# A change to a kernel

A Trainium2 kernel in raw Bass for eight cores. Each change is traced through the code before it is run; then its result is given, and at the end why.

## The inputs

From the reference program:

~~~python
kernel_name = 'mk_sandwich_d1_jaxref_2048_504ff4'
def setup_inputs(seed: int = 0):
    np.random.seed(seed)
    _w = jnp.asarray
    def _L0_attn_setup():
        import jax, jax.numpy as jnp
        import numpy as np
        NUM_HEADS = 16
        def _l2_normalize_complex(z):
            n = jnp.sqrt(jnp.sum(jnp.abs(z) ** 2, axis=-1, keepdims=True))
            return z / n
        key = jax.random.key(seed)
        k1, k2, k3, k4 = jax.random.split(key, 4)
        B, S, D = (4, 4096, 2048)
        scale = 1.0 / np.sqrt(D)
        return {'x': jax.random.normal(k1, (B, S, D), dtype=jnp.float32), 'W_q': jax.random.normal(k2, (D, D), dtype=jnp.float32) * scale, 'W_kv': jax.random.normal(k3, (D, D), dtype=jnp.float32) * scale, 'W_o': jax.random.normal(k4, (D, D), dtype=jnp.float32) * scale}
    _L0_attn_in = _L0_attn_setup()
    def _L0_ffn_setup():
        import jax, jax.numpy as jnp
        import numpy as np
        K = 2
        SCALING = 16.0 / 16.0
        key = jax.random.key(seed)
        ks = jax.random.split(key, 7)
        B, T, D, O, E, R = (2, 4096, 2048, 2048, 8, 16)
        return {'x': jax.random.normal(ks[0], (B, T, D), dtype=jnp.float32), 'W': jax.random.normal(ks[1], (O, D), dtype=jnp.float32) * (1.0 / np.sqrt(D)), 'b': jax.random.normal(ks[2], (O,), dtype=jnp.float32) * 0.02, 'lora_A': jax.random.normal(ks[3], (E, R, D), dtype=jnp.float32) * (1.0 / np.sqrt(D)), 'lora_B': jax.random.normal(ks[4], (E, O, R), dtype=jnp.float32) * 0.02, 'gate_w': jax.random.normal(ks[5], (E, D), dtype=jnp.float32) * 0.02, 'gate_b': jax.random.normal(ks[6], (E,), dtype=jnp.float32) * 0.02}
    _L0_ffn_in = _L0_ffn_setup()
    _d = {
        "L0_attn_x": _L0_attn_in["x"],
        "L0_attn_W_q": _L0_attn_in["W_q"],
        "L0_attn_W_kv": _L0_attn_in["W_kv"],
        "L0_attn_W_o": _L0_attn_in["W_o"],
        "L0_ffn_W": _L0_ffn_in["W"],
        "L0_ffn_b": _L0_ffn_in["b"],
        "L0_ffn_lora_A": _L0_ffn_in["lora_A"],
        "L0_ffn_lora_B": _L0_ffn_in["lora_B"],
        "L0_ffn_gate_w": _L0_ffn_in["gate_w"],
        "L0_ffn_gate_b": _L0_ffn_in["gate_b"],
    }
    _x0 = _d["L0_attn_x"]
    _d["L0_attn_x"] = jax.random.normal(jax.random.fold_in(jax.random.key(seed), 1), (8, 2048, 2048), dtype=_x0.dtype)
    del _x0
    return _d
~~~

## The kernel

This version passes the check below. Parts that the changes do not touch are left out, as marked.

~~~python
import numpy as np
import ml_dtypes
import concourse.bass as bass
import concourse.mybir as mybir
from concourse.bass_utils import run_bass_kernel_spmd
F32 = mybir.dt.float32
BF16 = mybir.dt.bfloat16
AF = mybir.ActivationFunctionType
ALU = mybir.AluOpType
D = 2048
S = 2048
NT = 16
HD = 128
NCH = 16
NSET = 16
EPS = 1e-5
NCORES = 8
BF = ml_dtypes.bfloat16
def _host_consts():
    j = np.arange(HD)
    f = np.arange(64)
    ang = 2.0 * np.pi * (np.outer(f, j) % HD) / HD
    alt = np.where(j % 2 == 0, 1.0, -1.0)
    fwd = np.zeros((HD, HD))
    fwd[:64] = np.cos(ang) / 8.0
    fwd[64:] = -np.sin(ang) / 8.0
    fwd[0] = (1.0 + alt) / 16.0
    fwd[64] = (1.0 - alt) / 16.0
    inv = np.zeros((HD, HD))
    inv[:, :64] = np.cos(ang).T / 128.0
    inv[:, 64:] = -np.sin(ang).T / 128.0
    inv[:, 0] = (1.0 + alt) / 256.0
    inv[:, 64] = (1.0 - alt) / 256.0
    bones = np.zeros((HD, HD))
    bones[:64, :64] = 1.0
    bones[64:, 64:] = 1.0
    sgn = -np.ones((HD, 1), dtype=np.float32)
    sgn[0] = 1.0
    sgn[64] = 1.0
    return dict(phit=np.ascontiguousarray(fwd.T).astype(BF), psi=inv.astype(BF),
                bones=bones.astype(BF), ident=np.eye(HD).astype(BF), sgn=sgn)
def slot_of(s, b):
    return 2 * b + s if s < 2 else 8 + 4 * (s - 2) + b
SLOTS = [(i % 2, i // 2) for i in range(8)] + [(s, b) for s in range(2, NSET) for b in range(4)]
LAST = len(SLOTS) - 1
NPART = [8, 8, 8, 4]
def fold_w_at(s, a):
    if s < 3:
        return 8 * s + 4 * a
    if s < 11:
        return 24 + 16 * (s - 3) + 4 * a
    return 152 + 8 * (s - 11) + 4 * a
def fold_o_at(h):
    return 24 + 16 * (h // 2) + 8 + 4 * (h % 2)
FIRST_FOLDS = [4, 5, 6, 7, 0, 1, 2, 3, 4, 5, 6, 7, 4, 5, 6, 7]
NFOLD = 192
def fold_bank(n):
    return FIRST_FOLDS[n] if n < 16 else 4 + n % 3
def fold_before(n):
    for m in range(n - 1, -1, -1):
        if fold_bank(m) == fold_bank(n):
            return m
    return None
def by_dve(n):
    return n < 24 and n % 2 == 1
def copied_act(n):
    return n // 2 + 1 if n < 24 else n - 11
def copied_dve(n):
    return (n + 1) // 2
def raw_slot_w(s, a):
    return 2 * s + a if s < 2 else a
def raw_count_w(s):
    return 1 if s < 2 else s
def ybank(t, nn):
    return 2 * ((2 * t + nn // 2) % 3) + nn % 2
def fbank(t, nn):
    return 2 * ((2 * (NT + t) + nn // 2) % 3) + nn % 2
def build_nc():
    nc = bass.Bass("TRN2", target_bir_lowering=False,
                   dynamic_dma_scratch_size=16384)
    xt_d = nc.dram_tensor("xt", [4, 128, 8192], F32, kind="ExternalInput")
    x_d = nc.dram_tensor("x", [S, D], F32, kind="ExternalInput")
    wq_d = nc.dram_tensor("wq", [D, D], F32, kind="ExternalInput")
    wkv_d = nc.dram_tensor("wkv", [D, D], F32, kind="ExternalInput")
    wot_d = nc.dram_tensor("wot", [D, D], F32, kind="ExternalInput")
    wt_d = nc.dram_tensor("wt", [D, D], F32, kind="ExternalInput")
    agw_d = nc.dram_tensor("agw", [128, NCH * 136], F32, kind="ExternalInput")
    bbt_d = nc.dram_tensor("bbt", [128, D], F32, kind="ExternalInput")
    bias_d = nc.dram_tensor("bias", [128, D], F32, kind="ExternalInput")
    gb_d = nc.dram_tensor("gb", [128, 8], F32, kind="ExternalInput")
    phit_d = nc.dram_tensor("phit", [HD, HD], BF16, kind="ExternalInput")
    psi_d = nc.dram_tensor("psi", [HD, HD], BF16, kind="ExternalInput")
    bones_d = nc.dram_tensor("bones", [HD, HD], BF16, kind="ExternalInput")
    ident_d = nc.dram_tensor("ident", [HD, HD], BF16, kind="ExternalInput")
    sgn_d = nc.dram_tensor("sgn", [HD, 1], F32, kind="ExternalInput")
    x1s_d = nc.dram_tensor("x1s", [S, D], BF16, kind="Internal")
    wos_d = nc.dram_tensor("wos", [128, 4 * 8192], BF16, kind="Internal")
    out_d = nc.dram_tensor("out", [S, D], F32, kind="ExternalOutput")
    XT = nc.alloc_sbuf_tensor("XT", [128, 32768], BF16)
    VH = nc.alloc_sbuf_tensor("VH", [128, 32768], BF16)
    WK = nc.alloc_sbuf_tensor("WK", [128, 39936], BF16)
    XTF = XT.bitcast(F32)
    WKF = WK.bitcast(F32)
    PHIT = nc.alloc_sbuf_tensor("PHIT", [HD, HD], BF16)
    PSI = nc.alloc_sbuf_tensor("PSI", [HD, HD], BF16)
    BONES = nc.alloc_sbuf_tensor("BONES", [HD, HD], BF16)
    IDENT = nc.alloc_sbuf_tensor("IDENT", [HD, HD], BF16)
    SM = nc.alloc_sbuf_tensor("SM", [128, 144], F32)
    RAW = [WK[:, i * 2048:(i + 1) * 2048] for i in range(4)]
    WF = [WK[:, 8192 + i * 4096:8192 + (i + 1) * 4096] for i in range(3)]
    KT = WK[:, 20480:24576]
    QT = WK[:, 24576:28672]
    KT2 = VH[:, 10 * 2048:12 * 2048]
    KC = WK[:, 28672:32768]
    SQ2 = [WK[:, 32768 + i * 1536:32768 + i * 1536 + 1024] for i in range(2)]
    SQS = [WK[:, 33792 + i * 1536:33792 + i * 1536 + 512] for i in range(2)]
    LNT = [WKF[:, 17920 + i * 512:17920 + (i + 1) * 512] for i in range(2)]
    INV = [WK[:, 37888 + i * 512:37888 + (i + 1) * 512] for i in range(2)]
    T1A = VH[:, 14 * 2048:16 * 2048]
    T1B = WK[:, 0:4096]
    STG = [VH[:, 12 * 2048:13 * 2048], VH[:, 13 * 2048:14 * 2048]]
    AGW = WK[:, 28672:30848]
    BBT = WK[:, 30848:32896]
    X = [WK[:, 32896:34944], WK[:, 34944:36992]]
    XN = WK[:, 36992:39040]
    XAS = [WK[:, 39040 + i * 128:39040 + (i + 1) * 128] for i in range(2)]
    XAST = [WK[:, 39296 + i * 128:39296 + (i + 1) * 128] for i in range(2)]
    BIAS = XTF[:, 2048:4096]
    X1R = [XT[:, 8192 + i * 2048:8192 + (i + 1) * 2048] for i in range(3)]
    Y = [XTF[:, 7168 + i * 2048:7168 + (i + 1) * 2048] for i in range(3)]
    def wchunk(c, lo, hi):
        base = WK if c < 14 else XT
        off = c * 2048 if c < 14 else (c - 14) * 2048
        return base[:, off + lo:off + hi]
    SGN = SM[:, 0:1]
    EPSC = SM[:, 1:2]
    ZERO = SM[:, 2:3]
    SUM = [SM[:, 3 + i:4 + i] for i in range(2)]
    NMEAN = [SM[:, 5 + i:6 + i] for i in range(2)]
    ST = SM[:, 8:32]
    MV = SM[:, 32:34]
    LV = SM[:, 34:35]
    RS = SM[:, 35:36]
    NMR = SM[:, 36:37]
# ... lines 145 to 148 left out
    GBB = SM[:, 72:80]
    LG = SM[:, 80:88]
    M8 = SM[:, 88:96]
    EX = SM[:, 96:104]
    W8 = SM[:, 104:112]
    NM1 = SM[:, 112:113]
    GS = SM[:, 113:114]
    GR = SM[:, 114:115]
    PS = nc.alloc_psum_tensor("PS", [128, 4096], F32)
    PSB = PS.bitcast(BF16)
    def bank(b, lo=0, hi=512):
        return PS[:, b * 512 + lo:b * 512 + hi]
    def spec(s):
        if s == 2:
            return KT2
        return KT if s % 2 == 0 else QT
    def spec_block(s, b):
        return spec(s).rearrange("p (r t) -> p r t", r=2)[:, :, b * 512:(b + 1) * 512]
    def sem(name):
        return nc.alloc_semaphore(name)
    d_phit, d_bones, d_sgn = sem("d_phit"), sem("d_bones"), sem("d_sgn")
    d_psi, d_ident, d_gb = sem("d_psi"), sem("d_ident"), sem("d_gb")
    d_raw = [sem("d_raw%d" % i) for i in range(4)]
    d_xt = [[sem("d_xt%d_%d" % (b, k)) for k in range(NPART[b])] for b in range(4)]
    d_stg = [[sem("d_stg%d%d" % (i, r)) for r in range(2)] for i in range(2)]
    d_wo = [sem("d_wo%d" % i) for i in range(4)]
    d_x = [sem("d_x%d" % i) for i in range(2)]
    d_w = [sem("d_w%d" % i) for i in range(16)]
    d_agw, d_bbt, d_bias = sem("d_agw"), sem("d_bbt"), sem("d_bias")
    d_x1s = [sem("d_x1s%d" % i) for i in range(2)]
    d_x1r = [sem("d_x1r%d" % i) for i in range(3)]
    d_out = [sem("d_out%d" % i) for i in range(3)]
    d_fin = [sem("d_fin%d" % i) for i in range(4)]
    folded = sem("pe_folded")
    projected = sem("pe_projected")
    normed = sem("pe_normed")
    multiplied = sem("pe_multiplied")
    headed = sem("pe_headed")
    turned = sem("pe_turned")
    transposed = sem("pe_transposed")
    fed = sem("pe_fed")
    summed = sem("act_summed")
    copied_a = sem("act_copied")
    evacuated = sem("act_evacuated")
    logged = sem("act_logged")
    inverted = sem("act_inverted")
    rstd_y = sem("act_rstd_y")
    rstd_x = sem("act_rstd_x")
    rstd_f = sem("act_rstd_f")
    exped = sem("act_exped")
    xnt_copied = sem("act_xnt_copied")
    turned_out = sem("act_turned_out")
    shifted = sem("act_shifted")
    eps_set = sem("dve_eps_set")
    centered = sem("dve_centered")
    copied_d = sem("dve_copied")
    squared = sem("dve_squared")
    scaled = sem("dve_scaled")
    scanned = sem("dve_scanned")
    qt_used = sem("dve_qt_used")
    vh_made = sem("dve_vh_made")
    var_y = sem("dve_var_y")
    x1_half = sem("dve_x1_half")
    var_x = sem("dve_var_x")
    xn_made = sem("dve_xn_made")
    maxed = sem("dve_maxed")
    gated = sem("dve_gated")
    added = sem("dve_added")
    var_f = sem("dve_var_f")
    nmr_made = sem("dve_nmr_made")
    finished = sem("dve_finished")
    def gpsimd_program(e):
        def load_w(s, a):
            i = raw_slot_w(s, a)
            if s == 2:
                e.wait_ge(folded, fold_w_at(0, a) + 4)
            elif s > 2:
                e.wait_ge(folded, fold_w_at(s - 1, a) + 4)
            src = wkv_d if s % 2 == 0 else wq_d
            h = 2 * (s // 2) + a
            e.dma_start(RAW[i], src.ap()[h * 128:(h + 1) * 128, :]).then_inc(d_raw[i], 16)
        def load_o(h):
            i = 2 + h % 2
            e.wait_ge(folded, fold_w_at(1, h) + 4 if h < 2 else fold_o_at(h - 2) + 4)
            e.dma_start(RAW[i], wot_d.ap()[h * 128:(h + 1) * 128, :]).then_inc(d_raw[i], 16)
        def load_xt(b):
            w = 8192 // NPART[b]
            for k in range(NPART[b]):
                e.dma_start(XT[:, b * 8192 + k * w:b * 8192 + (k + 1) * w],
                            xt_d.ap()[b, :, k * w:(k + 1) * w]).then_inc(d_xt[b][k], 16)
        for s in range(2):
            for a in range(2):
# ... lines 241 to 256 left out
        e.wait_ge(vh_made, 16)
        e.wait_ge(projected, LAST + 1)
        e.wait_ge(normed, LAST + 1)
        e.wait_ge(inverted, LAST + 1)
        for t in range(2):
            e.dma_start(X[t], x_d.ap()[t * 128:(t + 1) * 128, :]).then_inc(d_x[t], 16)
        for t in range(1, NT):
            if t < 15:
                e.dma_start(wchunk(t - 1, 0, 2048),
                            wt_d.ap()[(t - 1) * 128:t * 128, :]).then_inc(d_w[t - 1], 16)
            if t == 14:
                e.dma_start(AGW, agw_d.ap()).then_inc(d_agw, 16)
            if t == 15:
                e.dma_start(BBT, bbt_d.ap()).then_inc(d_bbt, 16)
                e.wait_ge(multiplied, 4 * 15 + 1)
                for c in (14, 15):
                    e.dma_start(wchunk(c, 0, 2048),
                                wt_d.ap()[c * 128:(c + 1) * 128, :]).then_inc(d_w[c], 16)
            if t + 1 < NT:
                u = t + 1
                e.wait_ge(d_x1s[u % 2], 16 * (u // 2))
                e.wait_ge(xn_made, u - 1)
                e.dma_start(X[u % 2], x_d.ap()[u * 128:(u + 1) * 128, :]).then_inc(d_x[u % 2], 16)
    def sync_program(e):
        e.dma_start(PHIT[:, :], phit_d.ap()).then_inc(d_phit, 16)
        e.dma_start(BONES[:, :], bones_d.ap()).then_inc(d_bones, 16)
        e.wait_ge(d_xt[0][NPART[0] - 1], 16)
        e.dma_start(SGN, sgn_d.ap()).then_inc(d_sgn, 16)
        e.dma_start(PSI[:, :], psi_d.ap()).then_inc(d_psi, 16)
        e.dma_start(IDENT[:, :], ident_d.ap()).then_inc(d_ident, 16)
        e.dma_start(GBB, gb_d.ap()).then_inc(d_gb, 16)
        for h in range(16):
            p, a = h // 2, h % 2
            e.wait_ge(copied_a, copied_act(fold_o_at(h) + 3))
            dst = wos_d.ap().rearrange("q (n c i) -> q n c i", n=4, c=16)
            src = STG[a].rearrange("q (n i) -> q n i", n=4)
            for r in range(2):
                e.dma_start(dst[a * 64:(a + 1) * 64, :, 2 * p + r, :],
                            src[r * 64:(r + 1) * 64]).then_inc(d_stg[a][r], 16)
        for a in range(2):
            for r in range(2):
                e.wait_ge(d_stg[a][r], 16 * 8)
        for nn in range(4):
            e.wait_ge(projected, slot_of(15, nn) + 1)
            e.dma_start(XT[:, nn * 8192:(nn + 1) * 8192],
                        wos_d.ap()[:, nn * 8192:(nn + 1) * 8192]).then_inc(d_wo[nn], 16)
        def load_x1(t):
            e.wait_ge(d_x1s[t % 2], 16 * (t // 2 + 1))
            if t >= 3:
                e.wait_ge(finished, t - 2)
            e.dma_start(X1R[t % 3], x1s_d.ap()[t * 128:(t + 1) * 128, :]).then_inc(d_x1r[t % 3], 16)
        for t in range(NT):
            if t == 15:
                e.wait_ge(multiplied, 4 * 15 + 1)
                e.dma_start(BIAS, bias_d.ap()).then_inc(d_bias, 16)
                e.wait_ge(multiplied, 4 * 15 + 2)
                for k in range(3):
                    load_x1(k)
            e.wait_ge(x1_half, 2 * t + 2)
            e.dma_start(x1s_d.ap()[t * 128:(t + 1) * 128, :], X[t % 2]).then_inc(d_x1s[t % 2], 16)
        for t in range(NT - 1):
            e.wait_ge(finished, t + 1)
            e.dma_start(out_d.ap()[t * 128:(t + 1) * 128, :], Y[t % 3]).then_inc(d_out[t % 3], 16)
            if t + 3 < NT:
                load_x1(t + 3)
        for ch in range(4):
            cs = slice(ch * 512, (ch + 1) * 512)
            e.wait_ge(finished, 16 + ch)
            e.dma_start(out_d.ap()[15 * 128:16 * 128, cs], Y[0][:, cs]).then_inc(d_fin[ch], 16)
        for k in range(3):
            e.wait_ge(d_out[k], 16 * 5)
        for ch in range(4):
            e.wait_ge(d_fin[ch], 16)
    def scalar_program(e):
        def sum_raw(s, a):
            i = raw_slot_w(s, a)
            e.wait_ge(d_raw[i], 16 * raw_count_w(s))
            k = 2 * s + a
            e.activation(RAW[i], RAW[i], AF.Identity, accum_out=SUM[k % 2]).then_inc(summed, 1)
        def copy_w(s, a, g):
            n = fold_w_at(s, a) + g
            e.wait_ge(folded, n + 1)
            if s >= 3 and g == 0:
                e.wait_ge(projected, slot_of(s - 3, 3) + 1)
            src = bank(fold_bank(n)).rearrange("p (c r f) -> p c r f", c=4, r=2)
            dst = WF[s % 3].rearrange("p (c r a f) -> p c r a f", c=16, r=2, a=2)[:, 4 * g:4 * g + 4, :, a, :]
            e.activation(dst, src, AF.Identity).then_inc(copied_a, 1)
        def copy_o(h, nn):
            n = fold_o_at(h) + nn
            e.wait_ge(folded, n + 1)
            if h >= 2 and nn == 0:
                for r in range(2):
                    e.wait_ge(d_stg[h % 2][r], 16 * (h // 2))
            e.activation(STG[h % 2][:, nn * 512:(nn + 1) * 512], bank(fold_bank(n)),
                         AF.Identity).then_inc(copied_a, 1)
        def evacuate(i):
            s, b = SLOTS[i]
            bk = 2 * (i % 2)
            e.wait_ge(projected, i + 1)
            if b == 0 and s >= 4 and s % 2 == 0:
                e.wait_ge(scanned, s // 2)
            if b == 0 and s >= 3 and s % 2 == 1:
                e.wait_ge(qt_used, s // 2)
            e.activation(spec_block(s, b), PS[:, bk * 512:(bk + 2) * 512].rearrange("p (r t) -> p r t", r=2),
                         AF.Identity).then_inc(evacuated, 1)
        def invert(i):
            e.wait_ge(normed, i + 1)
            e.activation(LNT[i % 2], bank(7), AF.Ln).then_inc(logged, 1)
            e.drain()
            if i >= 2:
                e.wait_ge(scaled, i - 1)
            e.activation(INV[i % 2], LNT[i % 2], AF.Exp, scale=-0.5).then_inc(inverted, 1)
# ... lines 369 to 398 left out
        for i, (s, b) in enumerate(SLOTS):
# ... lines 400 to 403 left out
            if b >= 2 and s <= 9:
# ... lines 405 to 411 left out
                copy_o(h, 3)
            elif fold and i == 8:
                copy_w(s + 1, b, 0)
                sum_raw(s + 1, 1)
# ... lines 416 to 418 left out
                copy_w(s + 1, b, 3)
            elif fold:
                copy_w(s + 1, b, 0)
                copy_w(s + 1, b, 1)
# ... lines 423 to 426 left out
                copy_w(s + 1, b, 3)
            else:
                if b == 3 and s + 2 < NSET:
                    sum_raw(s + 2, 0)
                invert(i - 1)
        evacuate(LAST)
        invert(LAST)
        def copy_xnt(t):
            for half in range(2):
                e.wait_ge(transposed, 2 * t + half + 1)
                dst = VH.rearrange("p (c n) -> p c n", c=16)[:, 8 * half:8 * half + 8, t * 128:(t + 1) * 128]
                src = PSB[:, (6 + half) * 1024:(7 + half) * 1024].rearrange("p (c n) -> p c n", c=8)
                e.activation(dst, src, AF.Identity).then_inc(xnt_copied, 1)
        for t in range(NT):
            e.wait_ge(var_y, t + 1)
            e.activation(LV, MV[:, 1:2], AF.Ln, bias=EPSC)
            e.drain()
            e.activation(RS, LV, AF.Exp, scale=-0.5).then_inc(rstd_y, 1)
            e.wait_ge(var_x, t + 1)
            e.activation(LV3, MV3[:, 1:2], AF.Ln, bias=EPSC)
            e.drain()
            e.activation(RS3, LV3, AF.Exp, scale=-0.5).then_inc(rstd_x, 1)
            if t < 15:
                copy_xnt(t)
        def gate(t):
            e.wait_ge(maxed, t + 1)
            e.activation(EX, LG, AF.Exp, bias=NM1).then_inc(exped, 1)
        def turn(t):
            e.wait_ge(turned, t + 1)
            if t >= 2:
                e.wait_ge(fed, 4 * (t - 2) + 4)
            e.activation(XAST[t % 2], PSB[:, 7 * 1024:7 * 1024 + 128], AF.Identity).then_inc(turned_out, 1)
        def rstd(t):
            e.wait_ge(var_f, t + 1)
            e.activation(LV, MV[:, 1:2], AF.Ln, bias=EPSC)
            e.drain()
            e.activation(RS, LV, AF.Exp, scale=-0.5).then_inc(rstd_f, 1)
        gate(0)
        turn(0)
        copy_xnt(15)
        for t in range(NT):
            if t + 1 < NT:
                gate(t + 1)
                turn(t + 1)
            rstd(t)
        e.wait_ge(nmr_made, 1)
        e.wait_ge(d_x1r[0], 16 * 6)
        for ch in range(1, 4):
            cs = slice(ch * 512, (ch + 1) * 512)
            e.activation(X1R[0][:, cs], X1R[0][:, cs], AF.Identity, bias=NMR).then_inc(shifted, 1)
    def vector_program(e):
        def center(s, a):
            i = raw_slot_w(s, a)
            k = 2 * s + a
            e.wait_ge(summed, k + 1)
            e.tensor_scalar_mul(NMEAN[k % 2], SUM[k % 2], -1.0 / D)
            e.drain()
            e.tensor_scalar(RAW[i], RAW[i], NMEAN[k % 2], None, ALU.add).then_inc(centered, 1)
        def copy_w(s, a, g):
            n = fold_w_at(s, a) + g
            e.wait_ge(folded, n + 1)
            src = bank(fold_bank(n)).rearrange("p (c r f) -> p c r f", c=4, r=2)
            dst = WF[s % 3].rearrange("p (c r a f) -> p c r a f", c=16, r=2, a=2)[:, 4 * g:4 * g + 4, :, a, :]
            e.tensor_copy(dst, src).then_inc(copied_d, 1)
        def square(i):
            s, b = SLOTS[i]
            src = spec_block(s, b)
            sq = SQ2[i % 2]
            e.wait_ge(evacuated, i + 1)
            if i >= 2:
                e.wait_ge(normed, i - 1)
            e.tensor_mul(sq.rearrange("p (r t) -> p r t", r=2), src, src)
            e.drain()
            e.tensor_add(SQS[i % 2], sq[:, 0:512], sq[:, 512:1024]).then_inc(squared, 1)
        def normalize(i):
            t = spec_block(*SLOTS[i])
            inv = INV[i % 2][:, None, :].broadcast_to([128, 2, 512])
            e.wait_ge(inverted, i + 1)
            e.tensor_mul(t, t, inv).then_inc(scaled, 1)
            e.drain()
        def scan(p, r):
            part = slice(r * 2048, (r + 1) * 2048)
            op = e.tensor_tensor_scan(KC[:, part], spec(2 * p)[:, part], ZERO.broadcast_to([128, 2048]),
                                      0.0, ALU.add, ALU.add)
            if r == 1:
                op.then_inc(scanned, 1)
                e.drain()
        def product_re(p):
# ... lines 515 to 525 left out
            e.drain()
            e.tensor_add(VH[:, 2 * p * 2048:(2 * p + 1) * 2048], lo, hi).then_inc(vh_made, 1)
            e.drain()
        def product_im(p):
            t1 = T1A if p < 7 else T1B
            lo, hi = t1[:, 0:2048], t1[:, 2048:4096]
            e.tensor_mul(lo, QT[:, 0:2048], KC[:, 2048:4096])
            e.tensor_mul(hi, QT[:, 2048:4096], KC[:, 0:2048]).then_inc(qt_used, 1)
            e.drain()
            e.tensor_add(VH[:, (2 * p + 1) * 2048:(2 * p + 2) * 2048], lo, hi).then_inc(vh_made, 1)
            e.drain()
        e.memset(ZERO, 0.0)
# ... lines 538 to 565 left out
        for i, (s, b) in enumerate(SLOTS):
# ... lines 567 to 586 left out
            elif b == 1:
                product_re(s // 2 - 1)
            elif b == 2:
                product_im(s // 2 - 1)
        square(LAST)
        normalize(LAST - 1)
        normalize(LAST)
        product_re(7)
        product_im(7)
        for t in range(NT):
            x = X[t % 2]
            for nn in range(4):
                e.wait_ge(multiplied, 4 * t + nn + 1)
                e.bn_stats(ST[:, 6 * nn:6 * nn + 6], bank(ybank(t, nn)))
            e.drain()
            e.bn_aggr(MV, ST).then_inc(var_y, 1)
            e.wait_ge(rstd_y, t + 1)
            e.scalar_tensor_tensor(NMR, MV[:, 0:1], -1.0, RS, ALU.mult, ALU.mult)
            e.drain()
            e.wait_ge(d_x[t % 2], 16 * (t // 2 + 1))
            e.tensor_scalar(x, x, NMR, None, ALU.add)
            e.drain()
            for half in range(2):
                b0 = ybank(t, 2 * half)
                hs = slice(half * 1024, (half + 1) * 1024)
                e.scalar_tensor_tensor(x[:, hs], PS[:, b0 * 512:(b0 + 2) * 512], RS, x[:, hs],
                                       ALU.mult, ALU.add).then_inc(x1_half, 1)
            e.drain()
            for ch in range(4):
                e.bn_stats(ST3[:, 6 * ch:6 * ch + 6], x[:, ch * 512:(ch + 1) * 512])
            e.drain()
            e.bn_aggr(MV3, ST3).then_inc(var_x, 1)
            e.wait_ge(rstd_x, t + 1)
            if t >= 1:
                e.wait_ge(transposed, 2 * t)
            e.tensor_scalar(XN, x, MV3[:, 0:1], RS3, ALU.subtract, ALU.mult).then_inc(xn_made, 1)
        def gate(t):
            e.wait_ge(headed, t + 1)
            if t == 0:
                e.wait_ge(d_gb, 16)
            e.tensor_add(LG, bank(6, 128, 136), GBB)
            e.drain()
            e.max(M8, LG)
            e.drain()
            e.tensor_scalar_mul(NM1, M8[:, 0:1], -1.0).then_inc(maxed, 1)
            e.wait_ge(exped, t + 1)
            e.scalar_tensor_tensor(W8, LG, M8[:, 1:2], EX, ALU.is_ge, ALU.mult, accum_out=GS)
            e.drain()
            e.reciprocal(GR, GS)
            e.drain()
            if t >= 2:
                e.wait_ge(turned, t - 1)
            e.scalar_tensor_tensor(XAS[t % 2].rearrange("p (a b) -> p a b", a=8),
                                   bank(6, 0, 128).rearrange("p (a b) -> p a b", a=8), GR,
                                   W8[:, :, None].broadcast_to([128, 8, 16]), ALU.mult,
                                   ALU.mult).then_inc(gated, 1)
        def add_bias(t, half):
            b0 = fbank(t, 2 * half)
            y = Y[t % 3][:, half * 1024:(half + 1) * 1024]
            e.wait_ge(fed, 4 * t + 2 * half + 2)
            if t == 0:
                e.wait_ge(d_bias, 16)
            if t >= 3:
                e.wait_ge(d_out[t % 3], 16 * (t // 3))
            e.tensor_add(y, PS[:, b0 * 512:(b0 + 2) * 512],
                         BIAS[:, half * 1024:(half + 1) * 1024]).then_inc(added, 1)
            e.drain()
            for k in range(2):
                ch = 2 * half + k
                e.bn_stats(ST[:, 6 * ch:6 * ch + 6], y[:, k * 512:(k + 1) * 512])
        def finish(t):
            y, x1 = Y[t % 3], X1R[t % 3]
            e.drain()
            e.bn_aggr(MV, ST).then_inc(var_f, 1)
            e.wait_ge(rstd_f, t + 1)
            e.scalar_tensor_tensor(NMR, MV[:, 0:1], -1.0, RS, ALU.mult, ALU.mult)
            e.drain()
            e.wait_ge(d_x1r[t % 3], 16 * (t // 3 + 1))
            e.tensor_scalar(x1, x1, NMR, None, ALU.add)
            e.drain()
            e.scalar_tensor_tensor(y, y, RS, x1, ALU.mult, ALU.add).then_inc(finished, 1)
# ... lines 668 to 675 left out
        for ch in (2, 3):
            cs = slice(ch * 512, (ch + 1) * 512)
            e.wait_ge(fed, 4 * 15 + ch + 1)
            e.tensor_add(y[:, cs], bank(fbank(15, ch)), BIAS[:, cs])
            e.drain()
# ... lines 681 to 694 left out
    def tensor_program(e):
        def free_fold_bank(n):
            m = fold_before(n)
            if m is None:
                return
            if by_dve(m):
                e.wait_ge(copied_d, copied_dve(m))
            else:
                e.wait_ge(copied_a, copied_act(m))
        def fold_w(s, a, g):
            n = fold_w_at(s, a) + g
            i = raw_slot_w(s, a)
            b = fold_bank(n)
            if g == 0:
                e.wait_ge(centered, 2 * s + a + 1)
            free_fold_bank(n)
            for k in range(4):
                c = 4 * g + k
                op = e.matmul(bank(b, k * 128, (k + 1) * 128), RAW[i][:, c * 128:(c + 1) * 128],
                              PHIT[:, :], start=True, stop=True)
            op.then_inc(folded, 1)
        def fold_o(h, nn):
            n = fold_o_at(h) + nn
            i = 2 + h % 2
            if nn == 0:
                e.wait_ge(d_raw[i], 16 * (2 + h // 2))
            if h == 0 and nn == 0:
                e.wait_ge(d_psi, 16)
            free_fold_bank(n)
            e.matmul(bank(fold_bank(n)), PSI[:, :], RAW[i][:, nn * 512:(nn + 1) * 512],
                     start=True, stop=True).then_inc(folded, 1)
        def spin(b, count):
            for _ in range(count):
                e.matmul(bank(b, 0, 128), PHIT[:, :], PHIT[:, :], start=True, stop=True)
        def project(i, r, c):
            s, b = SLOTS[i]
            op = e.matmul(bank(2 * (i % 2) + r), WF[s % 3][:, c * 256 + r * 128:c * 256 + (r + 1) * 128],
                          XT[:, b * 8192 + c * 512:b * 8192 + (c + 1) * 512],
                          start=(c == 0), stop=(c == NCH - 1))
            if (r, c) == (1, NCH - 1):
                op.then_inc(projected, 1)
        def begin_slot(i):
            s, b = SLOTS[i]
            if b == 0:
                n = fold_w_at(s, 1) + 3
                if by_dve(n):
                    e.wait_ge(copied_a, copied_act(n - 1))
                    e.wait_ge(copied_d, copied_dve(n))
                else:
                    e.wait_ge(copied_a, copied_act(n))
            if i >= 2:
                e.wait_ge(evacuated, i - 1)
        def part(i, k):
            b = SLOTS[i][1]
            m = NCH // NPART[b]
            if k == 0:
                begin_slot(i)
            if i % 2 == 0:
                e.wait_ge(d_xt[b][k], 16)
            for c in range(k * m, (k + 1) * m):
                for r in range(2):
                    project(i, r, c)
        def norm(i):
            e.wait_ge(squared, i + 1)
            if i == 0:
                e.wait_ge(d_bones, 16)
                e.wait_ge(copied_d, copied_dve(15))
            else:
                e.wait_ge(logged, i)
            e.matmul(bank(7), BONES[:, :], SQS[i % 2], start=True, stop=True).then_inc(normed, 1)
        e.wait_ge(d_phit, 16)
        spin(0, 128)
# ... lines 767 to 799 left out
        for i, (s, b) in enumerate(SLOTS):
# ... lines 801 to 803 left out
            fold = b < 2 and s + 1 < NSET
            first, step = (14, 5) if i == 8 else (4, 8)
            for r in range(2):
                for c in range(NCH):
                    project(i, r, c)
                    done = r * NCH + c + 1
                    g = (done - first) // step
                    at_fold = done == first + step * g and 0 <= g < 4
# ... lines 812 to 817 left out
        def multiply(t, nn, chunks):
            bk = ybank(t, nn)
            for c in chunks:
                op = e.matmul(bank(bk), VH[:, c * 2048 + t * 128:c * 2048 + (t + 1) * 128],
                              XT[:, nn * 8192 + c * 512:nn * 8192 + (c + 1) * 512],
                              start=(c == 0), stop=(c == NCH - 1))
            if c == NCH - 1:
                op.then_inc(multiplied, 1)
        def transpose_xn(t):
            e.wait_ge(xn_made, t + 1)
            for half in range(2):
                if t == 15 and half == 0:
                    e.wait_ge(gated, 1)
                elif t == 15:
                    e.wait_ge(turned_out, 1)
                elif t >= 1:
                    e.wait_ge(xnt_copied, 2 * t - 1 + half)
                for k in range(8):
                    c = 8 * half + k
                    op = e.transpose(PSB[:, (6 + half) * 1024 + k * 128:(6 + half) * 1024 + (k + 1) * 128],
                                     XN[:, c * 128:(c + 1) * 128], IDENT[:, :])
                op.then_inc(transposed, 1)
        e.wait_ge(evacuated, LAST)
        e.wait_ge(d_wo[0], 16)
        e.wait_ge(vh_made, 14)
        multiply(0, 0, range(14))
        norm(LAST)
        e.wait_ge(d_wo[1], 16)
        multiply(0, 1, range(14))
        e.wait_ge(evacuated, LAST + 1)
        e.wait_ge(d_wo[2], 16)
        multiply(0, 2, range(14))
# ... lines 850 to 856 left out
        multiply(0, 0, [15])
        for nn in range(1, 4):
            multiply(0, nn, [14, 15])
        for t in range(1, NT):
            for nn in range(4):
                u = 2 * t + nn // 2
                if u >= 3 and nn % 2 == 0:
                    e.wait_ge(x1_half, u - 2)
                if t == 1 and nn == 0:
                    multiply(1, 0, [14, 15])
                else:
                    multiply(t, nn, range(NCH))
            if t == 1:
                e.wait_ge(d_ident, 16)
                e.wait_ge(logged, LAST + 1)
            transpose_xn(t - 1)
        def head(t):
            if t == 0:
                e.wait_ge(d_agw, 16)
                e.wait_ge(xnt_copied, 2 * 15)
            elif t == 1:
                e.wait_ge(xnt_copied, 2 * 16)
            else:
                e.wait_ge(gated, t)
            for c in range(NCH):
                op = e.matmul(bank(6, 0, 136), VH[:, c * 2048 + t * 128:c * 2048 + (t + 1) * 128],
                              AGW[:, c * 136:(c + 1) * 136], start=(c == 0), stop=(c == NCH - 1))
            op.then_inc(headed, 1)
        def turn(t):
            e.wait_ge(gated, t + 1)
            if t >= 2:
                e.wait_ge(turned_out, t)
            e.transpose(PSB[:, 7 * 1024:7 * 1024 + 128], XAS[t % 2], IDENT[:, :]).then_inc(turned, 1)
        def feed(t, nn):
            u = 2 * t + nn // 2
            if nn % 2 == 0:
                if u < 3:
                    e.wait_ge(x1_half, 30 + u)
                else:
                    e.wait_ge(added, u - 2)
            for c in range(NCH):
                if t == 0 and nn == 0:
                    e.wait_ge(d_w[c], 16)
                e.matmul(bank(fbank(t, nn)), VH[:, c * 2048 + t * 128:c * 2048 + (t + 1) * 128],
                         wchunk(c, nn * 512, (nn + 1) * 512), start=(c == 0), stop=False)
        def feed_low(t, nn):
            if nn == 0:
                e.wait_ge(turned_out, t + 1)
            if t == 0 and nn == 0:
                e.wait_ge(d_bbt, 16)
            e.matmul(bank(fbank(t, nn)), XAST[t % 2], BBT[:, nn * 512:(nn + 1) * 512],
                     start=False, stop=True).then_inc(fed, 1)
        e.wait_ge(xnt_copied, 2)
        feed(0, 0)
        feed(0, 1)
        head(0)
        feed(0, 2)
        turn(0)
        feed(0, 3)
        transpose_xn(15)
        feed(1, 0)
        for nn in range(4):
            feed_low(0, nn)
        head(1)
        feed(1, 1)
        turn(1)
# ... lines 923 to 925 left out
        for nn in (2, 3):
            feed(1, nn)
            feed_low(1, nn)
        turn(2)
        for t in range(2, NT):
            for nn in range(4):
                feed(t, nn)
                feed_low(t, nn)
                if nn == 1 and t + 1 < NT:
                    head(t + 1)
            if t + 1 < NT:
                turn(t + 1)
    with nc.Block("main") as blk:
        @blk.sync
        def _(e):
            sync_program(e)
        @blk.gpsimd
        def _(e):
            gpsimd_program(e)
        @blk.scalar
        def _(e):
            scalar_program(e)
        @blk.vector
        def _(e):
            vector_program(e)
        @blk.tensor
        def _(e):
            tensor_program(e)
    return nc
_cached = {}
def _get_nc():
    if "nc" not in _cached:
        _cached["nc"] = build_nc()
    return _cached["nc"]
def make_in_maps(inputs):
    cs = _host_consts()
    W_q = np.asarray(inputs["L0_attn_W_q"], dtype=np.float32)
    W_kv = np.asarray(inputs["L0_attn_W_kv"], dtype=np.float32)
    W_o = np.asarray(inputs["L0_attn_W_o"], dtype=np.float32)
    W = np.asarray(inputs["L0_ffn_W"], dtype=np.float32)
    b = np.asarray(inputs["L0_ffn_b"], dtype=np.float32)
    lA = np.asarray(inputs["L0_ffn_lora_A"], dtype=np.float32)
    lB = np.asarray(inputs["L0_ffn_lora_B"], dtype=np.float32)
    gw = np.asarray(inputs["L0_ffn_gate_w"], dtype=np.float32)
    gb = np.asarray(inputs["L0_ffn_gate_b"], dtype=np.float32)
    x = np.asarray(inputs["L0_attn_x"], dtype=np.float32)
    wot = np.ascontiguousarray(W_o.T)
    wt = np.ascontiguousarray(W.T)
    A_allT = lA.reshape(128, D).T
    comb = np.concatenate([A_allT.reshape(NCH, 128, 128),
                           gw.T.reshape(NCH, 128, 8)], axis=2)
    agw = np.ascontiguousarray(comb.transpose(1, 0, 2)).reshape(128, NCH * 136)
    bbt = np.ascontiguousarray(lB.transpose(0, 2, 1)).reshape(128, D)
    bias = np.ascontiguousarray(np.broadcast_to(b[None, :], (128, D)))
    gbb = np.ascontiguousarray(np.broadcast_to(gb[None, :], (128, 8)))
    shared = dict(wq=np.ascontiguousarray(W_q), wkv=np.ascontiguousarray(W_kv),
                  wot=wot, wt=wt, agw=agw, bbt=bbt, bias=bias, gb=gbb, **cs)
    in_maps = []
    for core in range(NCORES):
        m = dict(shared)
        m["x"] = np.ascontiguousarray(x[core])
        m["xt"] = np.ascontiguousarray(
            x[core].reshape(4, 512, NCH, 128).transpose(0, 3, 2, 1)).reshape(4, 128, 8192)
        in_maps.append(m)
    return in_maps
def kernel(**inputs):
    nc = _get_nc()
    in_maps = make_in_maps(inputs)
    res = run_bass_kernel_spmd(nc, in_maps, core_ids=list(range(NCORES)))
    out = np.stack([np.asarray(r["out"], dtype=np.float32)
                    for r in res.results], axis=0)
    return out
~~~

## The check

Each version is built for the chip and then run in the instruction-level simulator with its race detector on. The run must end, and the outputs must be finite and agree with the reference within bounds. A version can fail by a data race, a semaphore race, a deadlock, NaN or inf, wrong values, a read of memory that it has not written, or a refusal by the build. The simulator fills memory that was never written with NaN and refuses most reads of bytes that still belong to an earlier tile.

## Change 1, to the kernel above

~~~diff
--- before.py
+++ after.py
@@ -72,9 +72,9 @@
 def raw_count_w(s):
     return 1 if s < 2 else s
 def ybank(t, nn):
+    return 2 * ((2 * t + nn // 2) % 4) + nn % 2
+def fbank(t, nn):
     return 2 * ((2 * t + nn // 2) % 3) + nn % 2
-def fbank(t, nn):
-    return 2 * ((2 * (NT + t) + nn // 2) % 3) + nn % 2
 def build_nc():
     nc = bass.Bass("TRN2", target_bir_lowering=False,
                    dynamic_dma_scratch_size=16384)
@@ -94,6 +94,7 @@
     ident_d = nc.dram_tensor("ident", [HD, HD], BF16, kind="ExternalInput")
     sgn_d = nc.dram_tensor("sgn", [HD, 1], F32, kind="ExternalInput")
     x1s_d = nc.dram_tensor("x1s", [S, D], BF16, kind="Internal")
+    xns_d = nc.dram_tensor("xns", [NT, 128, D], BF16, kind="Internal")
     wos_d = nc.dram_tensor("wos", [128, 4 * 8192], BF16, kind="Internal")
     out_d = nc.dram_tensor("out", [S, D], F32, kind="ExternalOutput")
     XT = nc.alloc_sbuf_tensor("XT", [128, 32768], BF16)
@@ -123,11 +124,22 @@
     BBT = WK[:, 30848:32896]
     X = [WK[:, 32896:34944], WK[:, 34944:36992]]
     XN = WK[:, 36992:39040]
+    XB = [WK[:, 28672:30720], WK[:, 30848:32896]]
     XAS = [WK[:, 39040 + i * 128:39040 + (i + 1) * 128] for i in range(2)]
     XAST = [WK[:, 39296 + i * 128:39296 + (i + 1) * 128] for i in range(2)]
     BIAS = XTF[:, 2048:4096]
     X1R = [XT[:, 8192 + i * 2048:8192 + (i + 1) * 2048] for i in range(3)]
     Y = [XTF[:, 7168 + i * 2048:7168 + (i + 1) * 2048] for i in range(3)]
+    def xb_index(t):
+        return t - 13 if t >= 14 else t % 2
+    def xb_uses(t):
+        return 0 if t == 15 else 7 if t == 14 else t // 2
+    def xblocks(t):
+        return (XB + [X[0]])[xb_index(t)]
+    def xn_rows(t):
+        return X1R[2] if t == 0 else VH[:, t * 2048:(t + 1) * 2048]
+    def xn(t, c):
+        return xn_rows(t).rearrange("p (n c) -> p c n", c=NCH)[:, c, :]
     def wchunk(c, lo, hi):
         base = WK if c < 14 else XT
         off = c * 2048 if c < 14 else (c - 14) * 2048
@@ -177,6 +189,8 @@
     d_agw, d_bbt, d_bias = sem("d_agw"), sem("d_bbt"), sem("d_bias")
     d_x1s = [sem("d_x1s%d" % i) for i in range(2)]
     d_x1r = [sem("d_x1r%d" % i) for i in range(3)]
+    d_xns = [sem("d_xns%d" % i) for i in range(3)]
+    d_xn = [sem("d_xn%d" % i) for i in range(NT)]
     d_out = [sem("d_out%d" % i) for i in range(3)]
     d_fin = [sem("d_fin%d" % i) for i in range(4)]
     folded = sem("pe_folded")
@@ -185,7 +199,6 @@
     multiplied = sem("pe_multiplied")
     headed = sem("pe_headed")
     turned = sem("pe_turned")
-    transposed = sem("pe_transposed")
     fed = sem("pe_fed")
     summed = sem("act_summed")
     copied_a = sem("act_copied")
@@ -196,7 +209,6 @@
     rstd_x = sem("act_rstd_x")
     rstd_f = sem("act_rstd_f")
     exped = sem("act_exped")
-    xnt_copied = sem("act_xnt_copied")
     turned_out = sem("act_turned_out")
     shifted = sem("act_shifted")
     eps_set = sem("dve_eps_set")
@@ -211,6 +223,7 @@
     x1_half = sem("dve_x1_half")
     var_x = sem("dve_var_x")
     xn_made = sem("dve_xn_made")
+    turned_x = sem("dve_turned_x")
     maxed = sem("dve_maxed")
     gated = sem("dve_gated")
     added = sem("dve_added")
@@ -265,13 +278,15 @@
                 e.dma_start(wchunk(t - 1, 0, 2048),
                             wt_d.ap()[(t - 1) * 128:t * 128, :]).then_inc(d_w[t - 1], 16)
             if t == 14:
+                e.wait_ge(d_xns[0], 64 * 7)
                 e.dma_start(AGW, agw_d.ap()).then_inc(d_agw, 16)
             if t == 15:
-                e.dma_start(BBT, bbt_d.ap()).then_inc(d_bbt, 16)
                 e.wait_ge(multiplied, 4 * 15 + 1)
                 for c in (14, 15):
                     e.dma_start(wchunk(c, 0, 2048),
                                 wt_d.ap()[c * 128:(c + 1) * 128, :]).then_inc(d_w[c], 16)
+                e.wait_ge(d_xns[1], 64 * 8)
+                e.dma_start(BBT, bbt_d.ap()).then_inc(d_bbt, 16)
             if t + 1 < NT:
                 u = t + 1
                 e.wait_ge(d_x1s[u % 2], 16 * (u // 2))
@@ -300,6 +315,13 @@
             e.wait_ge(projected, slot_of(15, nn) + 1)
             e.dma_start(XT[:, nn * 8192:(nn + 1) * 8192],
                         wos_d.ap()[:, nn * 8192:(nn + 1) * 8192]).then_inc(d_wo[nn], 16)
+        def store_xn(t):
+            e.wait_ge(turned_x, t + 1)
+            for a in range(4):
+                e.dma_start(xns_d.ap()[t].rearrange("(q i) (a n) -> a i q n", q=4, a=4)[a],
+                            xblocks(t).rearrange("p (q n) -> p q n", q=4)[32 * a:32 * a + 32]).then_inc(d_xns[xb_index(t)], 16)
+        def load_xn(t):
+            e.dma_start(xn_rows(t), xns_d.ap()[t]).then_inc(d_xn[t], 16)
         def load_x1(t):
             e.wait_ge(d_x1s[t % 2], 16 * (t // 2 + 1))
             if t >= 3:
@@ -310,10 +332,20 @@
                 e.wait_ge(multiplied, 4 * 15 + 1)
                 e.dma_start(BIAS, bias_d.ap()).then_inc(d_bias, 16)
                 e.wait_ge(multiplied, 4 * 15 + 2)
-                for k in range(3):
+                e.wait_ge(d_xns[0], 64)
+                load_xn(0)
+                for k in range(2):
                     load_x1(k)
             e.wait_ge(x1_half, 2 * t + 2)
             e.dma_start(x1s_d.ap()[t * 128:(t + 1) * 128, :], X[t % 2]).then_inc(d_x1s[t % 2], 16)
+            store_xn(t)
+        e.wait_ge(multiplied, 64)
+        for t in range(1, NT):
+            if t == 3:
+                e.wait_ge(fed, 4)
+                load_x1(2)
+            e.wait_ge(d_xns[xb_index(t)], 64 * (xb_uses(t) + 1))
+            load_xn(t)
         for t in range(NT - 1):
             e.wait_ge(finished, t + 1)
             e.dma_start(out_d.ap()[t * 128:(t + 1) * 128, :], Y[t % 3]).then_inc(d_out[t % 3], 16)
@@ -431,12 +463,6 @@
                 invert(i - 1)
         evacuate(LAST)
         invert(LAST)
-        def copy_xnt(t):
-            for half in range(2):
-                e.wait_ge(transposed, 2 * t + half + 1)
-                dst = VH.rearrange("p (c n) -> p c n", c=16)[:, 8 * half:8 * half + 8, t * 128:(t + 1) * 128]
-                src = PSB[:, (6 + half) * 1024:(7 + half) * 1024].rearrange("p (c n) -> p c n", c=8)
-                e.activation(dst, src, AF.Identity).then_inc(xnt_copied, 1)
         for t in range(NT):
             e.wait_ge(var_y, t + 1)
             e.activation(LV, MV[:, 1:2], AF.Ln, bias=EPSC)
@@ -446,8 +472,6 @@
             e.activation(LV3, MV3[:, 1:2], AF.Ln, bias=EPSC)
             e.drain()
             e.activation(RS3, LV3, AF.Exp, scale=-0.5).then_inc(rstd_x, 1)
-            if t < 15:
-                copy_xnt(t)
         def gate(t):
             e.wait_ge(maxed, t + 1)
             e.activation(EX, LG, AF.Exp, bias=NM1).then_inc(exped, 1)
@@ -463,7 +487,6 @@
             e.activation(RS, LV, AF.Exp, scale=-0.5).then_inc(rstd_f, 1)
         gate(0)
         turn(0)
-        copy_xnt(15)
         for t in range(NT):
             if t + 1 < NT:
                 gate(t + 1)
@@ -617,9 +640,13 @@
             e.drain()
             e.bn_aggr(MV3, ST3).then_inc(var_x, 1)
             e.wait_ge(rstd_x, t + 1)
-            if t >= 1:
-                e.wait_ge(transposed, 2 * t)
             e.tensor_scalar(XN, x, MV3[:, 0:1], RS3, ALU.subtract, ALU.mult).then_inc(xn_made, 1)
+            if t == 15:
+                e.wait_ge(d_x1s[0], 16 * 8)
+            elif t >= 2:
+                e.wait_ge(d_xns[xb_index(t)], 64 * xb_uses(t))
+            e.drain()
+            e.transpose(xblocks(t).rearrange("p (q j c) -> p q c j", q=4, c=NCH), XN).then_inc(turned_x, 1)
         def gate(t):
             e.wait_ge(headed, t + 1)
             if t == 0:
@@ -823,20 +850,6 @@
                               start=(c == 0), stop=(c == NCH - 1))
             if c == NCH - 1:
                 op.then_inc(multiplied, 1)
-        def transpose_xn(t):
-            e.wait_ge(xn_made, t + 1)
-            for half in range(2):
-                if t == 15 and half == 0:
-                    e.wait_ge(gated, 1)
-                elif t == 15:
-                    e.wait_ge(turned_out, 1)
-                elif t >= 1:
-                    e.wait_ge(xnt_copied, 2 * t - 1 + half)
-                for k in range(8):
-                    c = 8 * half + k
-                    op = e.transpose(PSB[:, (6 + half) * 1024 + k * 128:(6 + half) * 1024 + (k + 1) * 128],
-                                     XN[:, c * 128:(c + 1) * 128], IDENT[:, :])
-                op.then_inc(transposed, 1)
         e.wait_ge(evacuated, LAST)
         e.wait_ge(d_wo[0], 16)
         e.wait_ge(vh_made, 14)
@@ -860,44 +873,45 @@
         for t in range(1, NT):
             for nn in range(4):
                 u = 2 * t + nn // 2
-                if u >= 3 and nn % 2 == 0:
-                    e.wait_ge(x1_half, u - 2)
+                if u >= 4 and nn % 2 == 0:
+                    e.wait_ge(x1_half, u - 3)
                 if t == 1 and nn == 0:
                     multiply(1, 0, [14, 15])
                 else:
                     multiply(t, nn, range(NCH))
-            if t == 1:
-                e.wait_ge(d_ident, 16)
-                e.wait_ge(logged, LAST + 1)
-            transpose_xn(t - 1)
+                if t == 1 and nn == 1:
+                    e.wait_ge(logged, LAST + 1)
         def head(t):
             if t == 0:
                 e.wait_ge(d_agw, 16)
-                e.wait_ge(xnt_copied, 2 * 15)
-            elif t == 1:
-                e.wait_ge(xnt_copied, 2 * 16)
+                e.wait_ge(x1_half, 32)
             else:
                 e.wait_ge(gated, t)
+            e.wait_ge(d_xn[t], 16)
             for c in range(NCH):
-                op = e.matmul(bank(6, 0, 136), VH[:, c * 2048 + t * 128:c * 2048 + (t + 1) * 128],
+                op = e.matmul(bank(6, 0, 136), xn(t, c),
                               AGW[:, c * 136:(c + 1) * 136], start=(c == 0), stop=(c == NCH - 1))
             op.then_inc(headed, 1)
         def turn(t):
             e.wait_ge(gated, t + 1)
+            if t == 0:
+                e.wait_ge(d_ident, 16)
             if t >= 2:
                 e.wait_ge(turned_out, t)
             e.transpose(PSB[:, 7 * 1024:7 * 1024 + 128], XAS[t % 2], IDENT[:, :]).then_inc(turned, 1)
         def feed(t, nn):
             u = 2 * t + nn // 2
+            if nn == 0:
+                e.wait_ge(d_xn[t], 16)
             if nn % 2 == 0:
                 if u < 3:
-                    e.wait_ge(x1_half, 30 + u)
+                    e.wait_ge(x1_half, 29 + u)
                 else:
                     e.wait_ge(added, u - 2)
             for c in range(NCH):
                 if t == 0 and nn == 0:
                     e.wait_ge(d_w[c], 16)
-                e.matmul(bank(fbank(t, nn)), VH[:, c * 2048 + t * 128:c * 2048 + (t + 1) * 128],
+                e.matmul(bank(fbank(t, nn)), xn(t, c),
                          wchunk(c, nn * 512, (nn + 1) * 512), start=(c == 0), stop=False)
         def feed_low(t, nn):
             if nn == 0:
@@ -906,14 +920,12 @@
                 e.wait_ge(d_bbt, 16)
             e.matmul(bank(fbank(t, nn)), XAST[t % 2], BBT[:, nn * 512:(nn + 1) * 512],
                      start=False, stop=True).then_inc(fed, 1)
-        e.wait_ge(xnt_copied, 2)
         feed(0, 0)
         feed(0, 1)
         head(0)
         feed(0, 2)
         turn(0)
         feed(0, 3)
-        transpose_xn(15)
         feed(1, 0)
         for nn in range(4):
             feed_low(0, nn)
@@ -957,6 +969,8 @@
     if "nc" not in _cached:
         _cached["nc"] = build_nc()
     return _cached["nc"]
+def by_blocks(w):
+    return w.reshape(4, 16, 32, -1).transpose(1, 0, 2, 3).reshape(D, -1)
 def make_in_maps(inputs):
     cs = _host_consts()
     W_q = np.asarray(inputs["L0_attn_W_q"], dtype=np.float32)
@@ -970,10 +984,10 @@
     gb = np.asarray(inputs["L0_ffn_gate_b"], dtype=np.float32)
     x = np.asarray(inputs["L0_attn_x"], dtype=np.float32)
     wot = np.ascontiguousarray(W_o.T)
-    wt = np.ascontiguousarray(W.T)
+    wt = np.ascontiguousarray(by_blocks(W.T))
     A_allT = lA.reshape(128, D).T
-    comb = np.concatenate([A_allT.reshape(NCH, 128, 128),
-                           gw.T.reshape(NCH, 128, 8)], axis=2)
+    comb = np.concatenate([by_blocks(A_allT).reshape(NCH, 128, 128),
+                           by_blocks(gw.T).reshape(NCH, 128, 8)], axis=2)
     agw = np.ascontiguousarray(comb.transpose(1, 0, 2)).reshape(128, NCH * 136)
     bbt = np.ascontiguousarray(lB.transpose(0, 2, 1)).reshape(128, D)
     bias = np.ascontiguousarray(np.broadcast_to(b[None, :], (128, D)))
~~~

### Trace

1. Hunks in order.
 - `ybank` takes modulo 4 (banks 0-7); `fbank` counts from t=0 modulo 3.
 - New DRAM `xns`; new views `XB` over WK, `xblocks`, `xn_rows`, `xn`.
 - New semaphores `d_xns[3]`, `d_xn[16]`, `turned_x`; `transposed` and `xnt_copied` go.
 - Gpsimd: AGW waits `d_xns[0]` 448; BBT moves behind `d_xns[1]` 512.
 - Sync: `store_xn`, `load_xn`; `load_x1(2)` is deferred behind `fed` 4.
 - Scalar: `copy_xnt` goes.
 - Vector: XN loses its wait; a VectorE transpose writes `xblocks(t)`.
 - Tensor: `transpose_xn` goes, `x1_half` constants change, `d_xn` waits appear, the `d_ident` wait moves.
 - Host: `by_blocks` permutes the rows of `wt`, `lA` and `gw`.

2. Y banks. Tile pair u = 2t + nn//2 uses pair u%4, so its previous user is u-4. PE waits `x1_half, u - 3` for u>=4; count u-3 means half u-4 has been combined, and its bn_stats came earlier on VectorE. u=4 waits 1, u=17 waits 14, u=31 waits 28. All agree.

3. First use of banks 6 and 7, at u=3 (t=1, nn=2). Is an older reader still there? Bank 7 was read by ScalarE in `invert(LAST)`. The wait `e.wait_ge(logged, LAST + 1)` sits after nn=1 and before nn=2, which closes it. Bank 6 last held folds; the final fold is 152+32+4+3=191, and `begin_slot` for set 15 waits for its copy. Bank 4 for `multiply(1,0)` is the bank the old formula also gave.

4. Feed banks. Feed u=0 uses pair 0, last read at y index 28, needing `x1_half` 29; u=1 needs 30, u=2 needs 31. The code waits `29 + u`. Head uses bank 6, pair 3, last y index 31, and waits 32. Bank 7 is first written by `turn(0)` after `gated` 1, later still. For u>=3 `added, u - 2` means half u-3 was added, matching modulo 3. VectorE's `fbank` readers change with the same function.

5. Index arithmetic of the transpose. For partition 32a+i and input block b=16q+c, the 32x32 transpose gives element j = XN[32a+j, 512q+32c+i]. The output view `p (q j c) -> p q c j` puts it at 512q+16j+c. `store_xn` sends XB[32a+i, 512q+n] to xns row 32q+i, column 512a+n. With n=16j+c, the column is 16*(32a+j)+c. `xn(t,c)` reads column 16*token+c, so token 32a+j, partition 32q+i carries feature 512q+32c+i. `by_blocks` reshapes to [q,c,i] and transposes to [c,q,i], so row 128c+32q+i is feature 512q+32c+i. The contraction matches for `wt`, `lA` and `gw`. The residual `x` and output columns are not permuted, and need not be.

6. Legality. The transpose is SBUF to SBUF in bf16, with both dimensions multiples of 32, as the Trainium skill's VectorE page allows for 32x32 blocks. The output has partition plus three free dimensions. Whether the builder accepts a 2-D input beside a 4-D output of the same count is not stated by the Trainium skill; no printed line shows a refusal. The stationary operand steps 16 elements, inside the column range given on the TensorE page, and its partition dimension is dim 0. The stores slice partitions first, 32 by 4 by 512 on both sides, with no cast, from the sync queue.

7. XB reuse. Even t up to 12 use XB[0], uses 0..6. Odd t up to 13 use XB[1], uses 0..6; t=14 is XB[1] use 7; t=15 is X[0]. t=2 waits `d_xns[0]` 64, t=13 waits `d_xns[1]` 384, t=14 waits 448. Each store batch is four DMAs of 16. Could a wait be met by a mix of two batches? The next batch needs `turned_x`, which follows VectorE's wait for the earlier full 64. All consumers wait for multiples of 64, so that is closed.

8. Who else holds these bytes? XB[0] and XB[1] lie over KC, used by VectorE's own scans and products with a drain after the last multiply. The top of XB[1], 32768:32896, is SQ2[0], read on VectorE only. AGW covers XB[0]: seven stores complete at 448 before its load. BBT covers XB[1]: eight stores complete at 512. X[0] for t=15: the wait `d_x1s[0], 16 * 8` covers tile 14's store, and VectorE's reads of X[0] come earlier with drains between.

9. XN itself. PE no longer reads it; only the VectorE transpose does, behind `e.drain()`, which sits after the slot wait. The next write to XN is an iteration later, past several drains. Gpsimd's X reload still waits `xn_made, u - 1`. ScalarE loses only its copies: RS3 for t, then LV for t+1, are separated by `var_y`, which VectorE raises after `rstd_x`.

10. Loads of xn. t=0 goes to X1R[2] = XT 12288:14336, inside nn=1's slice; `multiplied` 62 frees it. For t>=1 the destination is VH slice t, once the source of every multiply; `e.wait_ge(multiplied, 64)` precedes. VH slice 0 stays idle. `head` and `feed` wait `d_xn[t]`, one use each. Does `load_x1(2)` overwrite xn(0) too early? It waits `fed` 4, raised by `feed_low(0,3)`, after head(0) and all of feed(0) on PE, where matmuls complete in order.

11. Cycles. Sync blocks on `fed` 4 at t=3, having issued load_xn(0..2). PE up to `feed_low(0,3)` needs xn 0 and 1, d_w, AGW, BBT, gate and turn for tile 0. Those depend on stores 0..15, all issued before that wait; bias and x1 tiles 0,1 are issued too. Gpsimd's 448 at t=14 needs store 12, for which X[12] is long loaded; X[15] follows. Sync at t=15 needs `multiplied` 62, hence `x1_half` 28 (tile 13). VectorE tile 15 needs tile 14's x1s store, issued before. load_xn(3..15) need only stores. No cycle appears.

12. Remaining counts. `d_x1r[2]` still receives tile 2 first, then 5 after `finished` 3; `d_x1r[0]` reaches 96. `d_ident` now precedes the first printed use of IDENT in `turn(0)`. Parts of vector_program, gpsimd_program, product_re, scalar_program and the tensor code are left out, so no finding rests there.

13. Weighing. No fault survives. The riskiest new access is load_xn(0) into X1R[2], shared with x1 tile 2; `e.wait_ge(fed, 4)` closes it. The residual doubt is the builder's handling of the VectorE transpose's shapes. The forecast is a pass.

Verdict before the run: it passes the check (chance of passing: 86 in 100).

### Result

The version passed the check. It also gave the right result on a Trainium2 chip.

## Why change 1 passed

A near version failed with a data race:

~~~text
RaceCondition: Single-core race (core 0)
READ(VH) without proper synchronization with prior op WRITE(VH) that updates d_xn1 to 16, but this READ only waited on d_xn1 >= 0. The prior op is SDMA packets on HWDGE queue of SP (qSPDynamicHW) engines 0,1,2,3,4,5,6,7,8,9,10,11,12,13,14,15 (#126 on engine 0).
Prior Instruction I-234 :  SP DMACopy out=[dt.bfloat16@VH_set+2048:[[32768, 128], [1, 2048]]] in=[dt.bfloat16@xns_set+262144:[[2048, 128], [1, 2048]]] queue=qSPDynamicHW mode=Copy oob_is_err=True cce_op=AluOpType.bypass single_packet=False ant_dge_precooked=True  update:S[d_xn1]+=16
[cut]
~~~

From that version to this one:

~~~diff
--- before.py
+++ after.py
@@ -333,4 +333,5 @@
                 e.dma_start(BIAS, bias_d.ap()).then_inc(d_bias, 16)
                 e.wait_ge(multiplied, 4 * 15 + 2)
+                e.wait_ge(d_xns[0], 64)
                 load_xn(0)
                 for k in range(2):
@@ -901,4 +902,6 @@
         def feed(t, nn):
             u = 2 * t + nn // 2
+            if nn == 0:
+                e.wait_ge(d_xn[t], 16)
             if nn % 2 == 0:
                 if u < 3:
@@ -918,5 +921,4 @@
             e.matmul(bank(fbank(t, nn)), XAST[t % 2], BBT[:, nn * 512:(nn + 1) * 512],
                      start=False, stop=True).then_inc(fed, 1)
-        e.wait_ge(d_xn[0], 16)
         feed(0, 0)
         feed(0, 1)
~~~

The easiest place to break is the order between `load_xn(t)` on the sync queue and PE's matmuls reading those bytes. `feed(1, 0)` is issued before `head(1)`, so the `d_xn` wait in `head` comes too late for tile 1. What keeps it right is in `feed`: `if nn == 0: e.wait_ge(d_xn[t], 16)`.

The near version had only `e.wait_ge(d_xn[0], 16)` ahead of the feeds. Its message names a write of VH at offset 2048, the bytes of `xn_rows(1)`, raising `d_xn1` to 16, and a read that waited only for 0. The reader's instruction is cut from the message, but in the code the matmuls of `feed(1, 0)` are the only reads of those bytes between that load and the wait in `head(1)`. The other added line, `e.wait_ge(d_xns[0], 64)`, orders the load of tile 0 behind its stores and does not bear on this read of VH. For the printed calls with t >= 3, `head(t)` precedes `feed(t, 0)` on PE, so its wait already covers the feeds there; the lines around `head(2)` are left out.

In the passing kernel before the change, `xnt_copied` waits stood there: 2 before the feeds, 30 in `head(0)`.

The rule, from the Trainium skill's DMA page: data has landed only once the full increment has arrived, so the reader has to be ordered behind that, as by its own wait or through another engine that waited for it.

The trace in hindsight. The forecast was right. Step 10 decided it: "`head` and `feed` wait `d_xn[t]`, one use each", though it did not note that `feed(1, 0)` comes before `head(1)`, which makes the wait in `feed` necessary.

Step 11 is false in "needs `multiplied` 62, hence `x1_half` 28": count 62 ends t=15, nn=1, where u is 30, and `u - 3` gives 27; 28 is first required at nn=2.

The doubt of step 6, a 2-D input beside a 4-D output of the VectorE transpose, is settled by the build and the chip run. Step 12 says that no finding rests on left-out lines, but step 3's finding for bank 6 uses a call of `begin_slot` for set 15 that is not printed. The printed `e.wait_ge(evacuated, LAST + 1)` also closes it, since ScalarE issues its fold copies before `evacuate(LAST)`.

To carry over. When a DMA load replaces an on-chip copy, list each reader in its engine's issue order and check that the first one waits on that tile's load semaphore, or is ordered behind another engine's wait on it; a wait in a later reader such as `head(1)` does not cover `feed(1, 0)`.
